# A change to a kernel

A Trainium2 kernel in raw Bass. Each change is traced through the code before it is run; then its result is given, and at the end why.

## The inputs

The reference program's inputs, by name, type and shape:

~~~text
dense_ctx: float32 [2048, 16]
ids: int32 [2048, 39]
tbl_0: float32 [1250, 16]
tbl_1: float32 [1250, 16]
tbl_2: float32 [125000, 16]
tbl_3: float32 [125000, 16]
tbl_4: float32 [12500, 16]
tbl_5: float32 [125000, 16]
tbl_6: float32 [125000, 16]
tbl_7: float32 [125000, 16]
tbl_8: float32 [1250, 16]
tbl_9: float32 [12500, 16]
tbl_10: float32 [12500, 16]
tbl_11: float32 [12500, 16]
tbl_12: float32 [12500, 16]
tbl_13: float32 [12500, 16]
tbl_14: float32 [1000, 16]
tbl_15: float32 [1000, 16]
tbl_16: float32 [125000, 16]
tbl_17: float32 [12500, 16]
tbl_18: float32 [1000, 16]
tbl_19: float32 [1000, 16]
tbl_20: float32 [1250, 16]
tbl_21: float32 [12500, 16]
tbl_22: float32 [1250, 16]
tbl_23: float32 [12500, 16]
tbl_24: float32 [12500, 16]
tbl_25: float32 [1250, 16]
tbl_26: float32 [125000, 16]
tbl_27: float32 [125000, 16]
tbl_28: float32 [1250, 16]
tbl_29: float32 [1250, 16]
tbl_30: float32 [12500, 16]
tbl_31: float32 [12500, 16]
tbl_32: float32 [12500, 16]
tbl_33: float32 [125000, 16]
tbl_34: float32 [125000, 16]
tbl_35: float32 [1250, 16]
tbl_36: float32 [125000, 16]
tbl_37: float32 [1250, 16]
tbl_38: float32 [1250, 16]
W_top1: float32 [272, 512]
b_top1: float32 [512]
W_top2: float32 [512, 256]
b_top2: float32 [256]
W_top3: float32 [256, 1]
L0_rec_w0: float32 [39, 39, 128]
L0_rec_w1: float32 [39, 64, 128]
L0_rec_w2: float32 [39, 64, 128]
L0_rec_b0: float32 [128]
L0_rec_b1: float32 [128]
L0_rec_b2: float32 [128]
~~~

## The kernel

This version passes the check below.

~~~python
import concourse.bass as bass
from concourse import mybir
from contextlib import ExitStack
F32 = mybir.dt.float32
F32R = mybir.dt.float32r
I32 = mybir.dt.int32
ALU = mybir.AluOpType
ACT = mybir.ActivationFunctionType
BATCH, NF, D, S, K1 = 2048, 39, 16, 128, 64
DENSE, H1, H2 = 16, 512, 256
GAP = 32
DX = 3 * GAP
TB = 128
TILES = BATCH // TB
DC = 4
CPT = D // DC
N = DC * TB
R2 = 2 * NF
NO = 3
R0 = NO * NF
T0 = 7
LAST0 = 2 * NF
T1 = 20
PAIRS = T1 // 2
PRE = 4
L1B, L2, STEPS = PAIRS - PRE, PAIRS, 2 * PAIRS
SPLIT = {0, 2, 5, 6, 7, 8, 10, 13, 14, 15, 17, 18}
RING = 4
XSLOTS = PAIRS + PRE
TRANSPOSE_AT, X2_AT = 0, 1
ROWS_AT, ROWS_COPY_AT = 2, 3
SUM_AT = [3, 5, 7, 9, 11, 12, 14]
SQUARE_LAG, CONTRACT_LAG = 2, 3
RELU2_AT, RELU1_AT, RELU0_AT = 3, 9, 19
SPL = sorted(SPLIT)
PLAIN = [k for k in range(STEPS) if k not in SPLIT]
NS, NS_PRE = len(SPL), sum(L1B <= k < L2 for k in SPL)
CREDIT = 2
FOLD_CREDIT = 9
Z_CREDIT = 1
AUX = 2 + T0
SCRATCH = 4
SINGLE = 2 * PRE + 1
SINGLE_STEPS = [k for k in range(STEPS) if (k + PRE if k < L1B else k - L1B if k < L2 else k - L2) == SINGLE // 2]
assert all(k in SPLIT for k in SINGLE_STEPS)
PER = dict(step=STEPS * CPT, split=NS * CPT, group=3 * CPT, aux=AUX * CPT)
def step_no(c, k, end=False):
    return PRE + STEPS * c + k - (PRE if end and k >= L2 else 0)
def splits_to(c, k, end=False):
    return NS_PRE + NS * c + sum(s <= k for s in SPL) - (NS_PRE if end and k >= L2 else 0)
def group_no(c, layer, skipped=0):
    return 3 * c + {2: 0, 1: 1, 0: 2}[layer] - skipped
def x_slot(chunk, p):
    return PRE * (chunk % 2) + p if p < PRE else PRE + p
def field(t, j):
    return NF - 1 if t == SINGLE else 2 * t + j - (2 if t > SINGLE else 0)
def fills(T, c, p):
    return 2 * T + c // 2 + 1 if p < PRE else CPT * T + c + 1
def build(nc, ids, tables, x0_dram, sel0_d, inc_d, w0a_d, w0b_d, w1_d, w2_d, b_d, dense_d, wt1_d, wx_d, bt1_d, wt2_d, bt2_d,
          wt3_d, out):
    ctx = ExitStack()
    with ctx:
        def sb(name, shape, dt=F32):
            return ctx.enter_context(nc.sbuf_tensor(name, shape, dt))
        def pb(name, shape):
            return ctx.enter_context(nc.psum_tensor(name, shape, F32))
        def sem(name):
            return ctx.enter_context(nc.semaphore(name))
        ids_sb = sb("ids_sb", [TB, TILES, NF], I32)
        idx = sb("idx", [TB, NF], I32)
        emb = sb("emb", [TB, NF, D])
        emb2 = sb("emb2", [TB, D, 2, NF])
        x2 = sb("x2", [R2, 2, N], F32R)
        sel0 = sb("sel0", [R2, T0 + 1, R0], F32R)
        rows_sb = sb("rows_sb", [NF, 2, N])
        sq = sb("sq", [R0, 2, N])
        xb = sb("xb", [128, XSLOTS, 2, N])
        xk1 = sb("xk1", [128, 2, N])
        xk2 = sb("xk2", [128, N])
        P = sb("P", [128, RING, 2, N])
        Ph = sb("Ph", [128, RING, 2, N], F32R)
        Pl = sb("Pl", [128, RING, 2, N], F32R)
        w0 = sb("w0", [R0, T0, S])
        wp = sb("wp", [128, len(PLAIN), 2, S])
        wh = sb("wh", [128, NS, 2, S], F32R)
        wl = sb("wl", [128, NS, 2, S], F32R)
        bias = sb("bias", [S, 3])
        direct = sb("direct", [128, 3, DC, TB])
        half = sb("half", [128, 2, TB])
        feat = sb("feat", [128, 2, BATCH])
        ident = sb("ident", [128, 128])
        dense = sb("dense", [DX, BATCH], F32R)
        wt3 = sb("wt3", [128, H2 // 128])
        bt1 = sb("bt1", [128, H1 // 128])
        bt2 = sb("bt2", [128, H2 // 128])
        xflat = xb[:, :, :, :].rearrange("p q j n -> p (q j n)")
        at = [0]
        def stage(rows, a, b):
            at[0] += a * b
            return xflat[0:rows, at[0] - a * b:at[0]].rearrange("p (a b) -> p a b", b=b)
        sel0_st, inc = stage(R2, T0 + 1, R0), stage(R0, T0, NF)
        w0a_st, w0b_st = stage(R0, T0, S), stage(R0, T0, S)
        w_st = stage(128, NS, 2 * S).rearrange("p q (j m) -> p q j m", j=2)
        xt = xb[:, :, :, :].rearrange("p q j n -> p (q j) n")
        wt1 = xt[:, 0:2, :]
        wt2 = xt[:, 2:4, :].rearrange("p a (b n) -> p (a b) n", n=H2)
        wx_st = xt[0:DX, 4, :]
        dense_st = xt[0:DX, 8:12, :].rearrange("p t n -> p (t n)")
        y_sb = xt[0:1, 12:16, :].rearrange("p t n -> p (t n)")
        h1 = xt[:, 16:24, :].rearrange("p (u m) n -> p u m n", u=2)
        h2 = xt[:, 24:28, :].rearrange("p (u m) n -> p u m n", u=2)
        assert SPL[5] < L2
        wt1h, wt1l = (v[:, 0:4].rearrange("p q j m -> p (q j m)").rearrange("p (t n) -> p t n", n=H1)
                      for v in (wh, wl))
        wx = wh[0:DX, 4:6].rearrange("p q j m -> p (q j m)")
        ps = pb("ps", [128, 8, N])
        z_ps = ps[:, 0:2, :]
        z0_ps = ps[:, 2, :]
        aux_ps = ps[:, 3:5, :]
        m1_ps, m2_ps, m3_ps = ps[:, 4:8, :], ps[:, 0:2, :], ps[:, 3, :]
        ids_in = sem("ids_in")
        weights_in = sem("weights_in")
        parts_made = sem("parts_made")
        weights_made = sem("weights_made")
        incident = sem("incident")
        idx_ready = sem("idx_ready")
        gathered = sem("gathered")
        high_done = sem("high_done")
        emb2_ready = sem("emb2_ready")
        settled = sem("settled")
        aux_ready = sem("aux_ready")
        aux_read = sem("aux_read")
        rows_written = sem("rows_written")
        rows_settled = sem("rows_settled")
        xb_in = [sem(f"xb_in_{q}") for q in range(XSLOTS)]
        products = sem("products")
        rounded = sem("rounded")
        low_ready = sem("low_ready")
        steps_done = sem("steps_done")
        squares_done = sem("squares_done")
        xk1_ready = sem("xk1_ready")
        xk2_ready = sem("xk2_ready")
        z_read = sem("z_read")
        folds = sem("folds")
        dense_in = sem("dense_in")
        mlp_in = sem("mlp_in")
        mlp_high = sem("mlp_high")
        mlp_low = sem("mlp_low")
        dense_high = sem("dense_high")
        dense_low = sem("dense_low")
        feat_high = sem("feat_high")
        feat_low = sem("feat_low")
        m1_ready = sem("m1_ready")
        m1_read = sem("m1_read")
        m2_ready = sem("m2_ready")
        m2_read = sem("m2_read")
        m3_ready = sem("m3_ready")
        m3_read = sem("m3_read")
        out_done = sem("out_done")
        block = ctx.enter_context(nc.Block())
        def dram_pair(k):
            if k >= L2:
                return w2_d[:, 2 * (k - L2):2 * (k - L2) + 2, :]
            p = (k + PRE) % PAIRS
            return w1_d[:, 2 * p:2 * p + 2, :]
        n_loads = 8 + STEPS
        all_steps = TILES * PER["step"]
        groups = TILES * PER["group"]
        blocks = BATCH // N
        def folds_for(s):
            tiles = (s + 1) * N // TB
            return FOLD_CREDIT + 3 * min(tiles * PER["group"] + 2, groups)
        def ring_left(s):
            return all_steps - RING + 1 + s
        def feat_block(s):
            return feat[:, :, s * N:(s + 1) * N]
        @block.sync
        def _(sp):
            sp.dma_start(ids_sb[:, :, :], ids.rearrange("(t p) f -> p t f", p=TB)).then_inc(ids_in, 16)
            for dst, src in ((w0a_st, w0a_d), (w0b_st, w0b_d), (inc, inc_d), (sel0_st, sel0_d),
                             (bias[:, :], b_d), (wt3[:, :], wt3_d), (bt1[:, :], bt1_d), (bt2[:, :], bt2_d)):
                sp.dma_start(dst, src).then_inc(weights_in, 16)
            for q, k in enumerate(SPL):
                sp.dma_start(w_st[:, q], dram_pair(k)).then_inc(weights_in, 16)
            for q, k in enumerate(PLAIN):
                sp.dma_start(wp[:, q], dram_pair(k)).then_inc(weights_in, 16)
            def write_rows(T, c):
                sp.wait_ge(aux_read, T * PER["aux"] + AUX * c + 2)
                sp.dma_start(x0_dram[c % SCRATCH, 0:NF, :], rows_sb[:, c % 2, :]).then_inc(rows_written, 16)
                sp.wait_ge(rows_written, 16 * (T * CPT + c + 1))
                sp.sem_inc(rows_settled, 1)
            def spread(c, p):
                q = x_slot(c, p)
                for j in range(2):
                    h, h2 = field(2 * p, j), field(2 * p + 1, j)
                    src = x0_dram[c % SCRATCH, h:h2 + 1:h2 - h, :]
                    sp.dma_start(xb[j * K1:(j + 1) * K1, q, :, :], src.unsqueeze(0).broadcast_to([K1, 2, N]))\
                        .then_inc(xb_in[q], 16)
            sp.wait_ge(weights_made, 6)
            sp.wait_ge(parts_made, 2)
            for c in range(2):
                write_rows(0, c)
                for p in range(PRE if c else PAIRS):
                    spread(c, p)
            def tile(T, last=False):
                for c in range(CPT):
                    if not (last and c >= 2):
                        write_rows(T, c + 2)
                    if last and c == CPT - 1:
                        continue
                    for p in range(PAIRS):
                        if last and c == 2 and p < PRE:
                            continue
                        sp.wait_ge(products, T * PER["step"] + step_no(c, L2 + p) + 1 + CREDIT)
                        spread(c + 2 if p < PRE else c + 1, p)
            with sp.Fori(0, TILES - 1) as T:
                tile(T)
            tile(TILES - 1, last=True)
            sp.wait_ge(products, CREDIT + PRE + all_steps - STEPS)
            sp.dma_start(wt1, wt1_d[0:256, :].rearrange("(t p) n -> p t n", p=128)).then_inc(mlp_in, 16)
            sp.dma_start(wt2, wt2_d.rearrange("(t p) n -> p t n", p=128)).then_inc(mlp_in, 16)
            sp.dma_start(wx_st, wx_d).then_inc(mlp_in, 16)
            sp.wait_ge(products, CREDIT + all_steps - (PAIRS - PRE))
            sp.dma_start(dense_st, dense_d).then_inc(dense_in, 16)
            sp.wait_ge(m3_read, BATCH // N)
            sp.dma_start(out.rearrange("(a n) o -> a (n o)", a=1), y_sb).then_inc(out_done, 16)
            sp.wait_ge(out_done, 16)
        @block.gpsimd
        def _(pool):
            for layer in range(3):
                pool.memset(direct[:, layer], 0.0).then_inc(folds, 3)
            pool.memset(ident[:, :], 0.0).then_inc(idx_ready, 1)
            pool.wait_ge(idx_ready, 1)
            pool.affine_select(out=ident[:, :], in_=ident[:, :], compare_op=ALU.not_equal, fill=1.0, base=0,
                               pattern=[[-1, 128]], channel_multiplier=1).then_inc(idx_ready, 1)
            pool.wait_ge(ids_in, 16)
            def settle():
                pool.sem_inc(settled, 1)
            def pick_ids(T):
                settle()
                pool.tensor_copy(idx[:, :], ids_sb[:, bass.ds(T, 1), :].rearrange("p a f -> p (a f)"))\
                    .then_inc(idx_ready, 1)
                pool.wait_ge(idx_ready, T + 3)
                settle()
            def gather(f):
                pool.indirect_dma_start(emb[:, f, :], None, tables[f],
                                        bass.IndirectOffsetOnAxis(ap=idx[:, f:f + 1], axis=0)).then_inc(gathered, 16)
            def split_emb(T):
                pool.wait_ge(gathered, (T + 1) * (16 * NF))
                settle()
                src = emb[:, :, :].rearrange("p f d -> p d f")
                pool.tensor_copy(emb2[:, :, 0, :].bitcast(F32R), src).then_inc(high_done, 1)
                pool.wait_ge(high_done, T + 1)
                pool.tensor_tensor(emb2[:, :, 1, :].bitcast(F32R), src, emb2[:, :, 0, :], ALU.subtract)\
                    .then_inc(emb2_ready, 1)
            def fold(n, layer, T, q):
                rows, col = {0: (slice(0, K1), 0), 1: (slice(K1, S), 0), 2: (slice(0, S), 1)}[layer]
                pool.wait_ge(z_read, Z_CREDIT + n + 1)
                r = direct[rows, layer]
                h = half[rows]
                f = feat[rows, col, bass.ds(T * TB, TB)]
                pool.tensor_tensor(h, r[:, 0:2], r[:, 2:4], ALU.add).then_inc(folds, 1)
                pool.wait_ge(folds, FOLD_CREDIT + 3 * n + 1)
                settle()
                if q == 0:
                    pool.tensor_tensor(f, h[:, 0], h[:, 1], ALU.add).then_inc(folds, 2)
                else:
                    pool.tensor_tensor(f, f, h[:, 0], ALU.add).then_inc(folds, 1)
                    pool.wait_ge(folds, FOLD_CREDIT + 3 * n + 2)
                    settle()
                    pool.tensor_tensor(f, f, h[:, 1], ALU.add).then_inc(folds, 1)
                pool.wait_ge(folds, FOLD_CREDIT + 3 * n + 3)
                settle()
            pick_ids(0)
            for f in range(NF):
                gather(f)
            split_emb(0)
            for g in range(2):
                fold(g, 0, 0, g)
            def tile(T, first=False, last=False):
                if not last:
                    pool.wait_ge(emb2_ready, T + 1)
                    pick_ids(T + 1)
                G = T * PER["group"] + 1
                for c in range(CPT):
                    skipped = int(last and c == CPT - 1)
                    if not (first and c == 0):
                        fold(G + group_no(c, 2, skipped), 2, T - (c == 0), (c - 1) % CPT)
                    if not last and c < 2:
                        for f in range(20 * c, min(20 * c + 20, NF)):
                            gather(f)
                        pool.wait_ge(gathered, 16 * (NF * (T + 1) + min(20 * c + 20, NF)))
                    fold(G + group_no(c, 1, skipped), 1, T, c)
                    if not last and c == 1:
                        pool.wait_ge(aux_ready, T * PER["aux"] + AUX * (c + 2) + 1)
                        split_emb(T + 1)
                    if not (last and c >= 2):
                        fold(G + group_no(c, 0), 0, T + (c + 2) // CPT, (c + 2) % CPT)
            tile(0, first=True)
            with pool.Fori(1, TILES - 1) as T:
                tile(T)
            tile(TILES - 1, last=True)
            fold(TILES * PER["group"] - 1, 2, TILES - 1, CPT - 1)
        @block.scalar
        def _(act):
            act.wait_ge(weights_in, 16 * n_loads)
            act.activation(sel0[:, :, :], sel0_st, ACT.Copy).then_inc(parts_made, 1)
            act.activation(wh[:, :, :, :], w_st, ACT.Copy).then_inc(parts_made, 1)
            act.activation(half[0:1, 0, 0:1], bias[0:1, 0:1], ACT.Copy).then_inc(z_read, Z_CREDIT)
            def copy_x2(T, number, slot):
                act.wait_ge(aux_ready, T * PER["aux"] + number + 1)
                act.activation(x2[:, slot, :], aux_ps[0:R2, number % 2, :], ACT.Copy).then_inc(aux_read, 1)
            def copy_rows(T, number, slot):
                act.wait_ge(aux_ready, T * PER["aux"] + number + 1)
                act.activation(rows_sb[:, slot, :], aux_ps[0:NF, number % 2, :], ACT.Copy).then_inc(aux_read, 1)
            def square(T, number, t):
                rows = LAST0 if t == T0 - 1 else R0
                act.wait_ge(aux_ready, T * PER["aux"] + number + 1)
                act.activation(sq[0:rows, t % 2, :], aux_ps[0:rows, number % 2, :], ACT.Square).then_inc(aux_read, 1)
            def round_(T, s):
                act.wait_ge(products, T * PER["step"] + s + 1 + CREDIT)
                act.activation(Ph[:, s % RING], P[:, s % RING], ACT.Copy).then_inc(rounded, 1)
            def relu(layer, chunk, n, before, z):
                lo, hi = slice(0, K1), slice(K1, S)
                b = bias[:, layer:layer + 1]
                if layer < 2:
                    xk, ready = ((xk1[:, chunk % 2], xk1_ready), (xk2, xk2_ready))[layer]
                    act.activation(xk[lo, :], z[lo], ACT.Relu, bias=b[lo])
                    act.activation(xk[hi, :], z[lo], ACT.Relu, bias=b[lo]).then_inc(ready, 1)
                rows_in = slice(0, S) if layer == 2 else hi
                rows_out = (lo, hi, slice(0, S))[layer]
                act.wait_ge(folds, FOLD_CREDIT + (3 * before + 1 if before is not None else 0))
                act.activation(direct[rows_out, layer].rearrange("p d b -> p (d b)"), z[rows_in], ACT.Relu,
                               bias=b[rows_in]).then_inc(z_read, 1)
            for g in range(2):
                copy_x2(0, AUX * g, g)
                copy_rows(0, AUX * g + 1, g)
                for t in range(T0):
                    square(0, AUX * g + 2 + t, t)
                    s = t - (T0 - PRE - 1)
                    if g and 0 <= s < PRE and L1B + s in SPLIT:
                        round_(0, s)
                act.wait_ge(squares_done, g + 1)
                relu(0, g, g, g - 1 if g else None, z0_ps)
            def tile(T, first=False, last=False):
                G = T * PER["group"] + 1
                for c in range(CPT):
                    end = last and c == CPT - 1
                    no0 = last and c >= 2
                    skipped = int(end)
                    for k in range(STEPS):
                        aux = AUX * (c + 2)
                        if k == X2_AT and not no0:
                            copy_x2(T, aux, c % 2)
                        if k == ROWS_COPY_AT and not no0:
                            act.wait_ge(rows_written, 16 * (T * CPT + c + 1))
                            copy_rows(T, aux + 1, c % 2)
                        if k - SQUARE_LAG in SUM_AT and not no0:
                            t = SUM_AT.index(k - SQUARE_LAG)
                            square(T, aux + 2 + t, t)
                        if k == RELU2_AT and not (first and c == 0):
                            act.wait_ge(steps_done, T * PER["step"] + step_no(c - 1, STEPS - 1) + 1)
                            n = G + group_no(c, 2, skipped)
                            relu(2, c - 1, n, None if first and c == 1 else n - 3 + skipped, z_ps[:, (c - 1) % 2])
                        if k == RELU1_AT:
                            act.wait_ge(steps_done, T * PER["step"] + step_no(c, L1B - 1) + 1)
                            n = G + group_no(c, 1, skipped)
                            relu(1, c, n, None if first and c == 0 else n - 3 + skipped, z_ps[:, c % 2])
                        if k in SPLIT and not (end and L1B <= k < L2):
                            round_(T, step_no(c, k, end))
                        if end and k == L2 + 3:
                            act.wait_ge(mlp_in, 3 * 16)
                            act.wait_ge(steps_done, all_steps - PAIRS)
                            act.activation(wt1h, wt1, ACT.Copy).then_inc(mlp_high, 1)
                            act.activation(wx, wx_st, ACT.Copy).then_inc(mlp_high, 1)
                        if end and k == STEPS - 1:
                            act.wait_ge(dense_in, 16)
                            act.activation(dense[:, :], dense_st, ACT.Copy).then_inc(dense_high, 1)
                        if k == RELU0_AT and not no0:
                            act.wait_ge(squares_done, T * CPT + c + 3)
                            n = G + group_no(c, 0)
                            relu(0, c + 2, n, n - (2 if first and c == 0 else 3), z0_ps)
            tile(0, first=True)
            with act.Fori(1, TILES - 1) as T:
                tile(T)
            tile(TILES - 1, last=True)
            def round_feat(s):
                act.wait_ge(folds, folds_for(s))
                act.wait_ge(steps_done, ring_left(s))
                act.activation(Ph[:, s], feat_block(s), ACT.Copy).then_inc(feat_high, 1)
            for s in range(blocks - 1):
                round_feat(s)
            act.wait_ge(steps_done, all_steps)
            relu(2, CPT - 1, groups - 1, groups - 3, z_ps[:, (CPT - 1) % 2])
            for s in range(blocks + 2):
                if s < blocks:
                    for m in range(H1 // 128):
                        act.wait_ge(m1_ready, 4 * s + m + 1)
                        if s >= 2:
                            act.wait_ge(m2_ready, 2 * (s - 1))
                        act.activation(h1[:, s % 2, m, :], m1_ps[:, m, :], ACT.Relu,
                                       bias=bt1[:, m:m + 1]).then_inc(m1_read, 1)
                if s == 1:
                    round_feat(blocks - 1)
                if 1 <= s <= blocks:
                    for m in range(H2 // 128):
                        act.wait_ge(m2_ready, 2 * (s - 1) + m + 1)
                        if s >= 3:
                            act.wait_ge(m3_ready, s - 2)
                        act.activation(h2[:, (s - 1) % 2, m, :], m2_ps[:, m, :], ACT.Relu,
                                       bias=bt2[:, m:m + 1]).then_inc(m2_read, 1)
                if s >= 2:
                    act.wait_ge(m3_ready, s - 1)
                    act.activation(y_sb[:, (s - 2) * N:(s - 1) * N], m3_ps[0:1, :], ACT.Copy).then_inc(m3_read, 1)
        @block.vector
        def _(dve):
            dve.memset(half[:, 1, 0:1], 0.0).then_inc(products, CREDIT)
            dve.wait_ge(weights_in, 16 * n_loads)
            dve.tensor_tensor(w0a_st, w0a_st, w0b_st, ALU.add).then_inc(weights_made, 1)
            dve.wait_ge(weights_made, 1)
            dve.tensor_scalar(w0[:, :, :], w0a_st, 0.5, None, ALU.mult).then_inc(weights_made, 1)
            dve.wait_ge(parts_made, 2)
            dve.tensor_tensor(wl[:, :, :, :], w_st, wh[:, :, :, :], ALU.subtract).then_inc(weights_made, 1)
            dve.wait_ge(weights_made, 3)
            for k in SINGLE_STEPS:
                q = SPL.index(k)
                dve.tensor_copy(wh[K1:, q, 1, :], wl[K1:, q, 1, :]).then_inc(weights_made, 1)
            dve.wait_ge(incident, 1)
            dve.scalar_tensor_tensor(out=w0[0:NF, 0, :], in0=aux_ps[0:NF, 0, 0:S], scalar=-0.5, in1=w0a_st[0:NF, 0, :],
                                     op0=ALU.mult, op1=ALU.add).then_inc(weights_made, 1)
            def product(T, s, slot, xk):
                dve.tensor_tensor(P[:, s % RING], xb[:, slot], xk.unsqueeze(1).broadcast_to([128, 2, N]), ALU.mult)\
                    .then_inc(products, 1)
            def low(T, s, count):
                dve.wait_ge(rounded, T * PER["split"] + count)
                dve.tensor_tensor(Pl[:, s % RING], P[:, s % RING], Ph[:, s % RING], ALU.subtract)\
                    .then_inc(low_ready, 1)
            dve.wait_ge(xk1_ready, 1)
            for s in range(PRE):
                dve.wait_ge(xb_in[s], 32)
                product(0, s, s, xk1[:, 0])
                if s and L1B + s - 1 in SPLIT:
                    low(0, s - 1, sum(L1B <= q < L1B + s for q in SPL))
            if L2 - 1 in SPLIT:
                low(0, PRE - 1, NS_PRE)
            def tile(T, last=False):
                for c in range(CPT):
                    end = last and c == CPT - 1
                    waiting = None
                    for k in range(STEPS):
                        if end and L1B <= k < L2:
                            if waiting:
                                low(T, *waiting)
                                waiting = None
                            continue
                        s = step_no(c, k, end)
                        if k == L1B:
                            dve.wait_ge(xk1_ready, T * CPT + c + 2)
                        if k == L2:
                            dve.wait_ge(xk2_ready, T * CPT + c + 1)
                        if k < L2:
                            ch, p = (c, PRE + k) if k < L1B else (c + 1, k - L1B)
                            dve.wait_ge(xb_in[x_slot(ch, p)], 32 * fills(T, ch, p))
                        dve.wait_ge(steps_done, T * PER["step"] + s - RING + 1)
                        if k < L1B:
                            product(T, s, x_slot(c, PRE + k), xk1[:, c % 2])
                        elif k < L2:
                            product(T, s, x_slot(c + 1, k - L1B), xk1[:, (c + 1) % 2])
                        else:
                            product(T, s, x_slot(c, k - L2), xk2[:, :])
                        if waiting:
                            low(T, *waiting)
                        waiting = (s, splits_to(c, k, end)) if k in SPLIT else None
                        if end and k == L2 + 5:
                            dve.wait_ge(mlp_high, 2)
                            dve.wait_ge(steps_done, all_steps - PAIRS)
                            dve.tensor_tensor(wt1l, wt1, wt1h, ALU.subtract).then_inc(mlp_low, 1)
                            r = slice(2 * GAP, DX)
                            dve.tensor_tensor(wx[r], wx_st[r], wx[r], ALU.subtract).then_inc(mlp_low, 1)
                    if waiting:
                        low(T, *waiting)
            with dve.Fori(0, TILES - 1) as T:
                tile(T)
            tile(TILES - 1, last=True)
            def low_feat(s):
                dve.wait_ge(steps_done, ring_left(s))
                dve.wait_ge(feat_high, s + 1)
                dve.tensor_tensor(Pl[:, s], feat_block(s), Ph[:, s], ALU.subtract).then_inc(feat_low, 1)
            dve.wait_ge(dense_high, 1)
            r = slice(GAP, 2 * GAP)
            dve.tensor_tensor(dense[r], dense_st[r], dense[r], ALU.subtract).then_inc(dense_low, 1)
            for s in range(blocks):
                low_feat(s)
        @block.tensor
        def _(pe):
            def transposes(number, quarter):
                for d in range(DC):
                    m = pe.transpose(aux_ps[0:R2, number % 2, d * TB:(d + 1) * TB],
                                     emb2[:, quarter * DC + d, :, :].rearrange("p a f -> p (a f)"), ident[:, :])
                m.then_inc(aux_ready, 1)
            def sums(number, t, slot):
                rows = LAST0 if t >= T0 - 1 else R0
                pe.matmul(aux_ps[0:rows, number % 2, :], sel0[:, t, 0:rows], x2[:, slot, :], start=True, stop=True)\
                    .then_inc(aux_ready, 1)
            def contract0(t):
                rows = LAST0 if t == T0 - 1 else R0
                m = pe.matmul(z0_ps, w0[0:rows, t, :], sq[0:rows, t % 2, :], start=t == 0, stop=t == T0 - 1)
                if t == T0 - 1:
                    m.then_inc(squares_done, 1)
            def contract(T, s, k, count, z, start, stop):
                if k not in SPLIT:
                    pe.wait_ge(products, T * PER["step"] + s + 1 + CREDIT)
                    for j in range(2):
                        m = pe.matmul(z, wp[:, PLAIN.index(k), j, :], P[:, s % RING, j, :], start=start and j == 0,
                                      stop=stop and j == 1)
                else:
                    q = SPL.index(k)
                    pe.wait_ge(rounded, T * PER["split"] + count)
                    twice = k in SINGLE_STEPS
                    for j in range(2):
                        for i, w in enumerate((wh,) if twice and j else (wh, wl)):
                            pe.matmul(z, w[:, q, j, :], Ph[:, s % RING, j, :], start=start and i + j == 0, stop=False)
                    pe.wait_ge(low_ready, T * PER["split"] + count)
                    for j in range(2):
                        rows = slice(0, K1 if twice and j else 128)
                        m = pe.matmul(z, wh[rows, q, j, :], Pl[rows, s % RING, j, :], start=False,
                                      stop=stop and j == 1)
                m.then_inc(steps_done, 1)
            pe.wait_ge(weights_in, 16 * n_loads)
            pe.wait_ge(weights_made, 1)
            for t in range(T0):
                m = pe.matmul(aux_ps[0:NF, 0, 0:S], inc[:, t, :], w0a_st[:, t, :], start=t == 0, stop=t == T0 - 1)
            m.then_inc(incident, 1)
            pe.wait_ge(weights_made, 6)
            pe.wait_ge(parts_made, 1)
            pe.wait_ge(idx_ready, 2)
            pe.wait_ge(emb2_ready, 1)
            for g in range(2):
                number = AUX * g
                if g:
                    pe.wait_ge(aux_read, number - 1)
                transposes(number, g)
                pe.wait_ge(aux_read, number + 1)
                sums(number + 1, T0, g)
                for t in range(T0):
                    pe.wait_ge(aux_read, number + 1 + t)
                    sums(number + 2 + t, t, g)
                    if t:
                        if t == 1:
                            pe.wait_ge(z_read, Z_CREDIT + g)
                        pe.wait_ge(aux_read, number + 2 + t)
                        contract0(t - 1)
                    if g and t >= T0 - PRE:
                        s = t - (T0 - PRE)
                        contract(0, s, L1B + s, sum(L1B <= q <= L1B + s for q in SPL), z_ps[:, 0, :], s == 0, False)
                pe.wait_ge(aux_read, AUX * (g + 1))
                contract0(T0 - 1)
            def tile(T, first=False, last=False):
                G = T * PER["group"] + 1
                for c in range(CPT):
                    end = last and c == CPT - 1
                    no0 = last and c >= 2
                    skipped = int(end)
                    z = z_ps[:, c % 2, :]
                    for k in range(STEPS):
                        number = AUX * (c + 2)
                        aux = T * PER["aux"] + number
                        if k == TRANSPOSE_AT and not no0:
                            pe.wait_ge(emb2_ready, T + 1 + (c + 2) // CPT)
                            pe.wait_ge(aux_read, aux - 1)
                            transposes(number, (c + 2) % CPT)
                        if k == ROWS_AT and not no0:
                            pe.wait_ge(aux_read, aux + 1)
                            sums(number + 1, T0, c % 2)
                        if k - CONTRACT_LAG in SUM_AT and not no0:
                            t = SUM_AT.index(k - CONTRACT_LAG)
                            if t == 0:
                                n = G + group_no(c - 1, 0) if not (first and c == 0) else 1
                                pe.wait_ge(z_read, Z_CREDIT + n + 1)
                            pe.wait_ge(aux_read, aux + 3 + t)
                            contract0(t)
                        if k in SUM_AT and not no0:
                            t = SUM_AT.index(k)
                            pe.wait_ge(aux_read, aux + 1 + t)
                            sums(number + 2 + t, t, c % 2)
                        if end and L1B <= k < L2:
                            continue
                        if k == L1B and not (first and c == 0):
                            pe.wait_ge(z_read, Z_CREDIT + G + group_no(c, 2) + 1)
                        if k == L2:
                            pe.wait_ge(z_read, Z_CREDIT + G + group_no(c, 1, skipped) + 1)
                        contract(T, step_no(c, k, end), k, splits_to(c, k, end),
                                 z_ps[:, (c + 1) % 2, :] if L1B <= k < L2 else z, k in (L1B, L2), k in (L1B - 1, STEPS - 1))
            tile(0, first=True)
            with pe.Fori(1, TILES - 1) as T:
                tile(T)
            tile(TILES - 1, last=True)
            pe.wait_ge(mlp_low, 2)
            for s in range(blocks + 2):
                if s < blocks:
                    if s == 0:
                        pe.wait_ge(dense_low, 1)
                    pe.wait_ge(feat_low, s + 1)
                    for m in range(H1 // 128):
                        if s:
                            pe.wait_ge(m1_read, 4 * (s - 1) + m + 1)
                        o_, ms = m1_ps[:, m, :], slice(m * 128, (m + 1) * 128)
                        pe.matmul(o_, wx[:, ms], dense[:, s * N:(s + 1) * N], start=True, stop=False)
                        for t in range(2):
                            for w, x in ((wt1h, Ph), (wt1l, Ph), (wt1h, Pl)):
                                i = pe.matmul(o_, w[:, t, ms], x[:, s, t, :], start=False, stop=t == 1 and x is Pl)
                        i.then_inc(m1_ready, 1)
                if 1 <= s <= blocks:
                    if s == 1:
                        pe.wait_ge(z_read, Z_CREDIT + groups)
                    pe.wait_ge(m1_read, 4 * s)
                    for m in range(H2 // 128):
                        if s >= 2:
                            pe.wait_ge(m2_read, 2 * (s - 2) + m + 1)
                        for t in range(H1 // 128):
                            i = pe.matmul(m2_ps[:, m, :], wt2[:, t, m * 128:(m + 1) * 128], h1[:, (s - 1) % 2, t, :],
                                          start=t == 0, stop=t == H1 // 128 - 1)
                        i.then_inc(m2_ready, 1)
                if s >= 2:
                    pe.wait_ge(m2_read, 2 * (s - 1))
                    if s >= 3:
                        pe.wait_ge(m3_read, s - 2)
                    for t in range(H2 // 128):
                        i = pe.matmul(m3_ps[0:1, :], wt3[:, t:t + 1], h2[:, (s - 2) % 2, t, :],
                                      start=t == 0, stop=t == H2 // 128 - 1)
                    i.then_inc(m3_ready, 1)
def kernel(**inputs):
    import numpy as np
    import concourse.bacc as bacc
    from concourse.bass_utils import run_bass_kernel_spmd
    a = {k: np.ascontiguousarray(v) for k, v in inputs.items()}
    i = np.arange(NF)
    sel0 = np.zeros((2, NF, T0 + 1, NO, NF), np.float32)
    sel0[:, i, T0, 0, i] = 1
    inc = np.zeros((NO, NF, T0, NF), np.float32)
    w = a["L0_rec_w0"]
    w0a = np.zeros((NO, NF, T0, S), w.dtype)
    w0b = np.zeros((NO, NF, T0, S), w.dtype)
    for t in range(T0):
        for r in range(NO):
            offset = NO * t + r
            if offset > NF // 2:
                continue
            j = (i + offset) % NF
            sel0[:, i, t, r, i] = 1
            sel0[:, j, t, r, i] = 1
            w0a[r, :, t] = w[i, j]
            if offset:
                w0b[r, :, t] = w[j, i]
                inc[r, i, t, i] = 1
                inc[r, i, t, j] = 1
    def tiled(w):
        p = w[[field(t, j) for t in range(T1) for j in range(2)]]
        return np.ascontiguousarray(p.reshape(T1, 2 * K1, S).transpose(1, 0, 2))
    def stacked(x):
        p = np.zeros((3, GAP, x.shape[1]), x.dtype)
        p[:, :DENSE] = x
        return p.reshape(DX, -1)
    arrays = {
        "ids": a["ids"],
        "sel0": sel0.reshape(R2, T0 + 1, R0), "inc": inc.reshape(R0, T0, NF),
        "w0a": w0a.reshape(R0, T0, S), "w0b": w0b.reshape(R0, T0, S),
        "w1": tiled(a["L0_rec_w1"]), "w2": tiled(a["L0_rec_w2"]),
        "b": np.ascontiguousarray(np.stack([a["L0_rec_b0"], a["L0_rec_b1"], a["L0_rec_b2"]], axis=1)),
        "dense": stacked(a["dense_ctx"].T),
        "wt1": a["W_top1"], "wx": stacked(a["W_top1"][256:]), "bt1": np.ascontiguousarray(a["b_top1"].reshape(H1 // 128, 128).T),
        "wt2": a["W_top2"], "bt2": np.ascontiguousarray(a["b_top2"].reshape(H2 // 128, 128).T),
        "wt3": np.ascontiguousarray(a["W_top3"].reshape(H2 // 128, 128).T),
    }
    names = list(arrays)
    for f in range(NF):
        arrays[f"tbl_{f}"] = a[f"tbl_{f}"]
    nc = bacc.Bacc("TRN2", target_bir_lowering=False, num_devices=1)
    ap = {k: nc.dram_tensor(f"{k}_in", v.shape, mybir.dt.from_np(v.dtype), kind="ExternalInput").ap()
          for k, v in arrays.items()}
    out = nc.dram_tensor("y_out", (BATCH, 1), F32, kind="ExternalOutput").ap()
    x0_dram = nc.dram_tensor("x0_dram", (SCRATCH, NF, N), F32, kind="Internal").ap()
    build(nc, ap["ids"], [ap[f"tbl_{f}"] for f in range(NF)], x0_dram, *[ap[k] for k in names[1:]], out)
    return run_bass_kernel_spmd(nc, [{f"{k}_in": v for k, v in arrays.items()}], core_ids=[0]).results[0]["y_out"]
~~~

## The check

Each version is built for the chip and then run in the instruction-level simulator with its race detector on. The run must end, and the outputs must be finite and agree with the reference within bounds. A version can fail by a data race, a semaphore race, a deadlock, NaN or inf, wrong values, a read of memory that it has not written, or a refusal by the build. The simulator fills memory that was never written with NaN and refuses most reads of bytes that still belong to an earlier tile.

## Change 1, to the kernel above

~~~diff
--- before.py
+++ after.py
@@ -277,29 +277,49 @@
             split_emb(0)
             for g in range(2):
                 fold(g, 0, 0, g)
-            def tile(T, first=False, last=False):
-                if not last:
-                    pool.wait_ge(emb2_ready, T + 1)
-                    pick_ids(T + 1)
+            def share(c, part):
+                at = [0, 3, 7, 10]
+                n = [10, 10, 10, 9][c]
+                base = 10 * c
+                return range(base + at[part], base + min(at[part + 1], n))
+            def tile(T, first=False, ahead=True, last=False):
                 G = T * PER["group"] + 1
                 for c in range(CPT):
                     skipped = int(last and c == CPT - 1)
+                    def gathers(part):
+                        if c < 2 and first:
+                            fields, of = list(range(20 * c, min(20 * c + 20, NF)))[part * 7:part * 7 + 7], T + 1
+                        elif c < 2 and not last:
+                            fields, of = share(c + 2, part), T + 1
+                        elif c >= 2 and ahead:
+                            fields, of = share(c - 2, part), T + 2
+                        else:
+                            return
+                        for f in fields:
+                            gather(f)
+                        pool.wait_ge(gathered, 16 * (NF * of + fields[-1] + 1))
+                    if first and c == 0:
+                        pool.wait_ge(emb2_ready, 1)
+                        pick_ids(1)
                     if not (first and c == 0):
                         fold(G + group_no(c, 2, skipped), 2, T - (c == 0), (c - 1) % CPT)
-                    if not last and c < 2:
-                        for f in range(20 * c, min(20 * c + 20, NF)):
-                            gather(f)
-                        pool.wait_ge(gathered, 16 * (NF * (T + 1) + min(20 * c + 20, NF)))
+                    gathers(0)
                     fold(G + group_no(c, 1, skipped), 1, T, c)
+                    gathers(1)
+                    if not (last and c >= 2):
+                        fold(G + group_no(c, 0), 0, T + (c + 2) // CPT, (c + 2) % CPT)
+                    gathers(2)
                     if not last and c == 1:
                         pool.wait_ge(aux_ready, T * PER["aux"] + AUX * (c + 2) + 1)
                         split_emb(T + 1)
-                    if not (last and c >= 2):
-                        fold(G + group_no(c, 0), 0, T + (c + 2) // CPT, (c + 2) % CPT)
+                        if ahead:
+                            pool.wait_ge(emb2_ready, T + 2)
+                            pick_ids(T + 2)
             tile(0, first=True)
-            with pool.Fori(1, TILES - 1) as T:
+            with pool.Fori(1, TILES - 2) as T:
                 tile(T)
-            tile(TILES - 1, last=True)
+            tile(TILES - 2, ahead=False)
+            tile(TILES - 1, ahead=False, last=True)
             fold(TILES * PER["group"] - 1, 2, TILES - 1, CPT - 1)
         @block.scalar
         def _(act):
~~~

### Trace

1. Hunks, all in the GpSimd block.
- `share(c, part)` is new and gives field ranges of quarter c.
- `tile` gains `ahead`. `pick_ids(T + 1)` leaves the tile top; `pick_ids(1)` stays for the first tile only. Touches `idx`, `idx_ready`, `emb2_ready`.
- `gathers(part)` issues the gathers in three parts around the folds. Touches `emb`, `idx`, `gathered`.
- `split_emb(T + 1)` moves after the layer-0 fold of c = 1, and `pick_ids(T + 2)` follows it. Touches `emb2`, `high_done`, `aux_ready`, `folds`, `z_read`.
- The loop becomes `Fori(1, TILES - 2)`, and tile 14 is peeled with `ahead=False`.

2. Field coverage. `share` with `at = [0, 3, 7, 10]`: quarter 0 gives 0-2, 3-6, 7-9; quarter 1 gives 10-12, 13-16, 17-19; quarter 2 gives 20-22, 23-26, 27-29; quarter 3 (n = 9) gives 30-32, 33-36, 37-38. For the first tile, c = 0 gives 0-6, 7-13, 14-19, and c = 1 slices `range(20, 39)` into 20-26, 27-33, 34-38. No list is empty, so `fields[-1]` exists on both lists and ranges. Every field is gathered once per tile.

3. Schedule per tile.
- T = 0: c = 0, 1 gather all of tile 1, then `split_emb(1)`, `pick_ids(2)`; c = 2, 3 gather fields 0-19 of tile 2.
- T = 1: c = 0, 1 gather fields 20-38 of tile 2, then `split_emb(2)`, `pick_ids(3)`.
- T = 13, the last loop trip: it finishes tile 14, runs `pick_ids(15)` (in range, TILES = 16) and gathers fields 0-19 of tile 15.
- T = 14: fields 20-38 of tile 15, `split_emb(15)`; c >= 2 returns.
- T = 15: `not last` and `ahead` are both false, so no gathers.
Sixteen tiles are each gathered and split once.

4. Counts on `gathered`. The prologue leaves 16·39 = 624. T = 0, c = 0, part 0 waits 16·(39 + 7) = 736, which is 624 + 7·16. At c = 1, part 2 the wait is 16·78 = 1248, equal to `(T + 1) * (16 * NF)` in `split_emb(1)`. At c = 2, part 0 (of = 2) the wait is 16·(78 + 3) = 1296. T = 14, c = 1, part 2 waits 16·(585 + 39) = 9984, the total of 624 gathers. Can a wait be met by increments other than the intended ones? The Trainium skill, "DMA: Bandwidth & Descriptors", warns that a wait on a semaphore shared by DMAs in flight can pass on a later DMA's early increments. Each wait here equals the total of everything issued so far, and the next batch is issued only after that wait, so no partial count reaches it.

5. Counts on `idx_ready` and `emb2_ready`. The ident setup gives 2, and `pick_ids(T)` waits T + 3. The picks still run in order 0, 1, 2 … 15, so `pick_ids(2)` waits 5, its own increment. `split_emb(T + 1)` raises `emb2_ready` to T + 2, the value in `pool.wait_ge(emb2_ready, T + 2)`.

6. Is `idx` overwritten while gathers still read it? `pick_ids(T + 2)` comes after `gathers(2)` of c = 1, whose wait covers field 38 of tile T + 1 and all before it. The gathers of tile T + 2 follow `pool.wait_ge(idx_ready, T + 3)` inside `pick_ids`. `pick_ids(1)` follows the 624 wait in `split_emb(0)`. Both directions are closed.

7. Is `emb` overwritten while `split_emb` reads it? The copy and the subtract both read `emb`. The copy is closed by `pool.wait_ge(high_done, T + 1)`, the subtract by `emb2_ready`. The first gather of tile T + 2 (c = 2) lies after `pool.wait_ge(emb2_ready, T + 2)`. With `ahead=False` that wait is absent, but no gather follows. The gathers of fields 20-38 in the next tile come later still, behind the same wait.

8. Is `emb2` overwritten before the transposes have read it? PE at T, c = 1 runs `transposes(27, 3)`, the last quarter of tile T. For T = 0 `aux_ready` then reads 18 + 9 + 1 = 28, and the kept wait is 0 + 9·3 + 1 = 28. The increment sits on the last transpose. The Trainium skill, "TensorE: Matmul & The Clock Gate", states that matmuls end in program order, so that increment covers all four.

9. Does the later `split_emb` close a cycle? PE at c = 2, k = 0 waits `emb2_ready >= T + 2`. GpSimd must now pass `fold(G + group_no(1, 0), ...)` first: for T = 0, n = 1 + 5 = 6, waiting `z_read >= 8`. That increment comes from ScalarE's `relu(0, ...)` at c = 1, k = 19. It needs `squares_done >= 4`, from PE's `contract0(6)` at c = 1, k = 14 + 3 = 17, which precedes c = 2. It also needs `folds >= 9 + 3·3 + 1 = 19`, from fold 3, long done. ScalarE's earlier work in c = 1 waits on `products`, `steps_done`, `aux_ready` and `rows_written` of steps up to c = 1, k = 18, and on `folds` up to fold 2. VectorE's `xb_in` waits at c = 1 need the spreads SP issues in its c = 0 trip, which rest on products of c = 0. None of these needs PE's c = 2 work. PE stalls for the fold and the split, then proceeds.

10. Fold order. Per c the folds remain layer 2, layer 1, layer 0, with the same numbers G + 3c, +1, +2. T = 14 uses `skipped = 0` and `last` false, exactly as the loop body did. `folds` therefore counts as before. The gathers wait only on DMA completion, so placing them between folds delays ScalarE's `folds` waits without blocking them.

11. Neighbours on GpSimd. Each `fold` ends with `pool.wait_ge(folds, FOLD_CREDIT + 3 * n + 3)` and `settle()`, so its adds are complete before a gather issues; folds touch `direct`, `half` and `feat`, which gathers do not. In the loop body the new waits sit after gathers or folds. Three gather waits per chunk each precede the next batch. `16 * (NF * of + fields[-1] + 1)` is a register expression of the same form as the removed one. Peeled tile 14 passes Python integers to `bass.ds`, as tiles 0 and 15 do. No buffers are added.

12. Weighing. Coverage, semaphore totals and the reuse hazards close on printed lines, and the delayed split forms no cycle. The riskiest new access is the early gather of tile T + 2 into `emb` at c = 2, right after the split read it; `pool.wait_ge(emb2_ready, T + 2)` before `pick_ids(T + 2)` closes it. The version is expected to pass.

Verdict before the run: it passes the check (chance of passing: 85 in 100).

### Result

The version passed the check. It also gave the right result on a Trainium2 chip.

## Why change 1 passed

A near version failed with a data race:

~~~text
RaceCondition: Serialization hazard (Pool instruction with Q7 core 4 reading SBUF partitions 64-79 then Pool instruction with Q7 core 0 reading SBUF partitions 64-79): the earlier instruction completes at semaphore $106 >= 736 and engine Pool has only waited for $106 >= 624 when the current instruction issues; two Q7 cores both reading, or both writing, the same 16 SBUF partitions at the same time can corrupt data and hang the Pool engine (seen on trn2 hardware). Make the Pool engine wait for the earlier instruction's completion before it issues the current one.
Earlier instruction:
[cut]
~~~

From that version to this one:

~~~diff
--- before.py
+++ after.py
@@ -289,12 +289,14 @@
                     def gathers(part):
                         if c < 2 and first:
-                            for f in list(range(20 * c, min(20 * c + 20, NF)))[part * 7:part * 7 + 7]:
-                                gather(f)
+                            fields, of = list(range(20 * c, min(20 * c + 20, NF)))[part * 7:part * 7 + 7], T + 1
                         elif c < 2 and not last:
-                            for f in share(c + 2, part):
-                                gather(f)
+                            fields, of = share(c + 2, part), T + 1
                         elif c >= 2 and ahead:
-                            for f in share(c - 2, part):
-                                gather(f)
+                            fields, of = share(c - 2, part), T + 2
+                        else:
+                            return
+                        for f in fields:
+                            gather(f)
+                        pool.wait_ge(gathered, 16 * (NF * of + fields[-1] + 1))
                     if first and c == 0:
                         pool.wait_ge(emb2_ready, 1)
~~~

The gathers now stand between folds and share GpSimd with them. The line that keeps this right is the wait ending every `gathers(part)`: `pool.wait_ge(gathered, 16 * (NF * of + fields[-1] + 1))`.

The near version has no such wait. Its message names an earlier instruction completing at 736, with Pool having waited for 624. The prologue's `split_emb(0)` waits 16·39 = 624; fields 0-6 of tile 1 bring 624 + 7·16 = 736, the wait value for T = 0, c = 0, part 0. The earlier instruction is likely a gather of that batch. The later one is likely the first add of the following `fold(..., 1, T, c)`, whose rows `slice(K1, S)` start at partition 64, matching partitions 64-79.

The deciding rule comes from the message: two Q7 cores reading, or writing, the same 16 SBUF partitions at once can corrupt data and hang Pool, so Pool must wait for the earlier completion.

The original kernel held such a wait between its gathers and the layer-1 fold. The other direction is closed by `pool.wait_ge(folds, FOLD_CREDIT + 3 * n + 3)`. This version was also right on the chip; the near version there: not run.

The trace in hindsight. The trace reached the pass without naming the risk the near version shows. Step 4 recounted the deciding wait correctly (736, 1248, 1296, 9984) but treated it only as a count on a shared semaphore. Step 11 closed fold-then-gather by the `folds` wait, and closed gather-then-fold with "folds touch `direct`, `half` and `feat`, which gathers do not". That is true but insufficient: the message's rule concerns shared partitions, not buffers, and the `gathered` wait closes it. Step 12 named the `emb` reuse as riskiest instead. Step 11's claim about the register expression rested on likeness to the removed line; the build accepted it. The run ended, as step 9 forecast.

To carry over. When indirect gathers are interleaved with GpSimd compute instructions, check that GpSimd waits for the full completion count of each gather batch before a compute instruction in which a different Q7 core reads, or writes, the same 16 SBUF partitions as in the gather, even where the two touch different buffers.
